# A change to a kernel

A Trainium2 kernel in raw Bass. Each change is traced through the code before it is run; then its result is given, and at the end why.

## The inputs

From the reference program:

~~~python
kernel_name = 'mk_conv_preact_d4_conv_nchw32_28bf94'
~~~

The reference program's inputs, by name, type and shape:

~~~text
x: float32 [16, 32, 128, 128]
L0_conv_A_a: float32 [128, 128]
L0_conv_A_m: float32 [128, 128]
L0_conv_beta: float32 [3]
L0_conv_W_add: float32 [128, 128]
L0_conv_W_mod: float32 [128, 128]
L0_conv_W1: float32 [128, 256]
L0_conv_b1: float32 [128]
L0_conv_w2: float32 [128]
L0_conv_b2: float32 [1]
L1_conv_offset_conv_w: float32 [18, 32, 3, 3]
L1_conv_offset_conv_b: float32 [18]
L1_conv_gn_offset_w: float32 [18]
L1_conv_gn_offset_b: float32 [18]
L1_conv_in_proj_w: float32 [36, 9]
L1_conv_conv1d_w: float32 [18, 4]
L1_conv_conv1d_b: float32 [18]
L1_conv_x_proj_w: float32 [33, 18]
L1_conv_dt_proj_w: float32 [18, 1]
L1_conv_dt_proj_b: float32 [18]
L1_conv_A_log: float32 [18, 16]
L1_conv_A_b_log: float32 [18, 16]
L1_conv_D_ssm: float32 [18]
L1_conv_out_proj_w: float32 [9, 18]
L1_conv_altho: float32 []
L1_conv_dsc_w: float32 [32, 32, 9, 1]
L1_conv_dsc_b: float32 [32]
L1_conv_gn_w: float32 [32]
L1_conv_gn_b: float32 [32]
L2_conv_weight: float32 [32, 32, 3, 3]
L2_conv_bias: float32 [32]
L3_conv_conv1_w: float32 [32, 160, 3, 3]
L3_conv_conv1_b: float32 [32]
L3_conv_conv2_w: float32 [32, 32, 3, 3]
L3_conv_conv2_b: float32 [32]
L3_conv_conv3_w: float32 [32, 32, 3, 3]
L3_conv_conv3_b: float32 [32]
L3_conv_conv4_w: float32 [32, 32, 3, 3]
L3_conv_conv4_b: float32 [32]
L3_conv_conv5_w: float32 [32, 32, 3, 3]
L3_conv_conv5_b: float32 [32]
L3_conv_conv6_w: float32 [32, 32, 3, 3]
L3_conv_conv6_b: float32 [32]
L3_conv_conv7_w: float32 [32, 32, 3, 3]
L3_conv_conv7_b: float32 [32]
L3_conv_deconv1_w: float32 [32, 32, 2, 2]
L3_conv_deconv1_b: float32 [32]
L3_conv_deconv2_w: float32 [32, 32, 2, 2]
L3_conv_deconv2_b: float32 [32]
L3_conv_deconv3_w: float32 [32, 32, 2, 2]
L3_conv_deconv3_b: float32 [32]
~~~

## The kernel

This version passes the check below. Parts that the changes do not touch are left out, as marked.

~~~python
from contextlib import ExitStack
import concourse.bass as bass
from concourse import mybir
F32 = mybir.dt.float32
BF16 = mybir.dt.bfloat16
ACT = mybir.ActivationFunctionType
ALU = mybir.AluOpType
AX = mybir.AxisListType
P = 128
T = 32
H = 128
W = 128
GROUPS = 16
EPS = 1e-5
class Memory:
    def __init__(self, nc, ctx, stage):
        self.nc, self.ctx, self.stage, self.sems = nc, ctx, stage, []
# ... lines 18 to 21 left out
    def sb(self, name, shape, dt=F32):
        return self.ctx.enter_context(self.nc.sbuf_tensor(f"{self.stage}_{name}", shape, dt))
    def bank(self, name, n=1, dt=F32):
        return self.ctx.enter_context(self.nc.psum_tensor(f"{self.stage}_{name}", [P, 512 * n], dt))
    def sem(self, name):
        self.sems.append(self.nc.alloc_semaphore(f"{self.stage}_{name}"))
        return self.sems[-1]
def at(first, n=1):
    return bass.ds(first, n)
def norm_table(nc, stage, x, table, pair_mean, B):
    C = x.shape[1]
    image = x.rearrange("b c h w -> b (c h w)").rearrange("b (p n) -> b p n", p=P)
    N = C * H * W // P
    CH = N // 512
    with ExitStack() as ctx:
        m = Memory(nc, ctx, stage)
        xt = m.sb("xt", [P, 2, N])
        parts = m.sb("parts", [P, B, CH, 6])
        aggr = m.sb("aggr", [P, B, 2])
        mv = m.sb("mv", [P, B, 2])
        gm = m.sb("gm", [P, B, 2])
        sq = m.sb("sq", [P, B])
        var = m.sb("var", [P, B])
        dev = m.sb("dev", [P, B])
        out = m.sb("out", [P, B, 2])
        pm = m.sb("pm", [P, P])
        eps = m.sb("eps", [P, 1])
# ... lines 49 to 52 left out
        block = ctx.enter_context(nc.Block())
        @block.sync
        def _(sp):
            sp.dma_start(pm[:, :], pair_mean).then_inc(s_pm, 16)
            with sp.Fori(0, B // 2) as j:
                for u in range(2):
                    sp.wait_ge(s_free, j * 2 + u + 1)
                    sp.dma_start(xt[:, u, :], image[at(j * 2 + u), :, :].rearrange("b p n -> p (b n)")).then_inc(s_load[u], 16)
            sp.wait_ge(s_tab, 2)
            sp.dma_start(table.rearrange("b p s -> p b s"), out[:, :, :]).then_inc(s_out, 16)
            sp.wait_ge(s_out, 16)
# ... lines 64 to 94 left out
        def _(pe):
            pe.wait_ge(s_pm, 16)
            pe.wait_ge(s_mv, 1)
            pe.matmul(ps[:, 0:2 * B], pm[:, :], mv[:, :, :].rearrange("p b s -> p (b s)"), start=True, stop=True).then_inc(s_mm, 1)
        @block.scalar
        def _(act):
            act.wait_ge(s_v, 3)
            act.activation(dev[:, :], var[:, :], ACT.Sqrt, bias=eps[:, 0:1]).then_inc(s_sqrt, 1)
MAKERS = "agvvvgvvagvvvgvvagvvvgvvagvvvgvv"
def layer0_maker(r):
    return MAKERS[r]
def layer0(nc, x, table, step_table, own_term, ident, aaT, amT, beta, waT, wmT, wuT, wvT, b1, w2, b2, out, B):
    G = 4
    N = B * T // G
    LAG = 1
    QB = 8
    R = 32
# ... lines 112 to 116 left out
    with ExitStack() as ctx:
        m = Memory(nc, ctx, "l0")
        idn = m.sb("idn", [P, P])
# ... lines 120 to 138 left out
        gn = m.sb("gn", [P, 2, 2, 2])
# ... lines 140 to 150 left out
        mx = m.sb("mx", [P, QB, 4, G, P])
# ... lines 152 to 157 left out
        ot = m.sb("ot", [P, 2, G, P])
# ... lines 159 to 161 left out
        w_in = m.sem("w_in")
        x_in = [m.sem("x_in0"), m.sem("x_in1")]
        stored = [m.sem("stored0"), m.sem("stored1")]
# ... lines 165 to 170 left out
        block = ctx.enter_context(nc.Block())
        @block.sync
        def _(sp):
            weights = ((idn[:, :], ident), (given[:, 0, :], aaT), (given[:, 1, :], amT), (given[:, 2, :], waT),
# ... lines 175 to 182 left out
            def load(i, u):
                sp.dma_start(xs[:, u, :, :], xg[at(i)].rearrange("i c t d -> (i c) t d")).then_inc(x_in[u], 16)
                sp.dma_start(gn[:, u, :, :], tg[at(i), :, 0, :].broadcast_to([P, 2, 2])).then_inc(x_in[u], 16)
                sp.dma_start(stp[:, u, :], step_table[at(i), :].broadcast_to([P, 1 + G])).then_inc(x_in[u], 16)
            def store(i, u):
                sp.wait_ge(out_ready, i + 1)
                sp.dma_start(og[at(i)].rearrange("i c t d -> (i c) t d"), ot[:, u, :, :]).then_inc(stored[u], 16)
# ... lines 190 to 236 left out
        def _(g):
# ... lines 238 to 269 left out
            def finish(i, u, pair):
                g.wait_ge(z_ready, i + 1)
                g.wait_ge(stored[u], pair * 16 + 16)
                g.tensor_tensor(ot[:, u, :, :], zs[:, :, :], xs[:, u, :, :], ALU.add).then_inc(out_ready, 1)
# ... lines 274 to 288 left out
        def _(act):
            act.wait_ge(beta_max, 1)
            act.activation(bex[:, :], bt[:, :], ACT.Exp, bias=bsm[:, 0:1]).then_inc(beta_exp, 1)
            act.wait_ge(w_in, 16 * 12)
# ... lines 293 to 295 left out
            def normalise(n, jn, un):
                act.wait_ge(x_in[un], jn * 48 + 48)
                for k in range(2):
                    ins = act.activation(h[:, un, 2 * k:2 * k + 2, :], xs[:, un, 2 * k:2 * k + 2, :], ACT.Identity,
                                         scale=gn[:, un, k, 0:1], bias=gn[:, un, k, 1:2])
                ins.then_inc(h_ready, 1)
# ... lines 302 to 304 left out
            def copy_projections(n, jn, un):
# ... lines 306 to 308 left out
                act.activation(puN[:, un, :, :], p_t[:, :], ACT.Identity, scale=-1.0, bias=nb1[:, 0:1]).then_inc(pu_ready, 1)
            def copy_corrections(n, jn, un):
                act.wait_ge(cor_done, n + 1)
                act.activation(cb[:, un, :], p_m[:, 0:G], ACT.Identity, scale=own[:, 0:1], bias=b2c[:, 0:1]).then_inc(cb_ready, 1)
# ... lines 313 to 315 left out
            def sigmoids(i, u):
                act.wait_ge(cb_ready, i + 1)
                act.wait_ge(dot_done, i * R + (R + QB))
                for t in range(G):
                    ins = act.activation(sg[:, t, :], p_s[:, 512 * u + P * t:512 * u + P * (t + 1)], ACT.Sigmoid,
                                         bias=cb[:, u, t:t + 1])
# ... lines 322 to 335 left out
            def group(i, u, following, before):
                act.wait_ge(pu_ready, i + 1)
                for r in range(R):
# ... lines 339 to 348 left out
                    if maker[r] == "a":
                        act.wait_ge(dot_done, i * R + (r + 1))
                        for q in range(4):
                            for t in range(G):
                                ins = act.activation(mx[:, r % QB, q, t, :], pv[:, u, t, :], ACT.Relu,
                                                     bias=puP[:, u, t, R * q + r:R * q + r + 1])
# ... lines 355 to 365 left out
        def _(pe):
            pe.wait_ge(w_in, 16 * 12)
# ... lines 368 to 396 left out
            def mix(i, u):
# ... lines 398 to 405 left out
            def group(i, u, following, before):
                for r in range(R):
                    pe.wait_ge({"v": max_by_v, "a": max_by_a, "g": max_by_g}[maker[r]], i * made_by[maker[r]] + maker[:r + 1].count(maker[r]))
                    for q in range(4):
                        ins = pe.matmul(p_s[R * q:R * (q + 1), 512 * u:512 * (u + 1)], w2z[:, 31 - r:63 - r],
                                        mx[:, r % QB, q, :, :].rearrange("p t v -> p (t v)"),
                                        start=r == 0, stop=r == R - 1, tile_position=(0, R * q))
                    ins.then_inc(dot_done, 1)
                    if before is not None and r == 7:
                        weighted_sums(i - 1, 1 - u)
                    if before is not None and r == 8:
                        mix(i - 1, 1 - u)
                    if r == 16:
                        modulation(i, u)
                    if following is not None and r == 16:
                        transposes(i + 1, 1 - u)
                    if following is not None and r == 22:
                        projections(i + 1, 1 - u)
                    if following is not None and r == 24:
                        pe.wait_ge(mT_ready, i + 1)
                        corrections(i + 1, 1 - u)
# ... lines 427 to 535 stand in the diff
NC = L // LC
HALO = 3
def sequences(nc, off, table, gw, gb, seq, B):
    HB = B // 2
    R = HB * K
    SEG = 8
    n_seg = NC // SEG
    rows = SEG * LC // W
    offk = off.rearrange("b c h w -> b c (h w)")
    tb = table.rearrange("b (c q) s -> b c q s", c=off.shape[1])
    with ExitStack() as ctx:
        m = Memory(nc, ctx, "l1s")
        shifts = m.sb("shifts", [R, 2, SEG * LC])
        fwd = m.sb("fwd", [R, 2, SEG * LC])
        bwd = m.sb("bwd", [R, 2, SEG * LC])
        tab = m.sb("tab", [R, 2, 2])
# ... lines 552 to 554 left out
        t_in, zeroed, sc_mul, sc_ready, tanh_done, flip_done = (m.sem(n) for n in "t_in zeroed sc_mul sc_ready tanh_done flip_done".split())
        offset_in = [m.sem("offset_in0"), m.sem("offset_in1")]
        stored = [m.sem("stored0"), m.sem("stored1")]
        block = ctx.enter_context(nc.Block())
# ... lines 559 to 564 left out
        def _(sp):
            for b in range(HB):
                part = slice(K * b, K * (b + 1))
                for hf in range(2):
                    sp.dma_start(tab[part, hf, :], tb[hf * HB + b, 0:K, 0, :]).then_inc(t_in, 16)
                sp.dma_start(wb[part, 0:1], gw.rearrange("(p a) -> p a", a=1)[0:K]).then_inc(t_in, 16)
                sp.dma_start(wb[part, 1:2], gb.rearrange("(p a) -> p a", a=1)[0:K]).then_inc(t_in, 16)
            for n, (hf, g) in enumerate(steps):
                u = n % 2
                if n >= 2:
                    sp.wait_ge(tanh_done, n - 1)
                for b in range(HB):
                    sp.dma_start(shifts[K * b:K * (b + 1), u, :], offk[hf * HB + b, 0:K, g * SEG * LC:(g + 1) * SEG * LC]).then_inc(offset_in[u], 16)
        @block.scalar
        def _(act):
            act.wait_ge(zeroed, 1)
# ... lines 581 to 584 left out
            for n, (hf, g) in enumerate(steps):
# ... lines 586 to 589 left out
                src = shifts[:, u, :].rearrange("p (h pair w) -> p h w pair", pair=2, w=W)
                dst = fwd[:, u, :].rearrange("p (h w pair) -> p h w pair", pair=2, w=W)
                act.activation(dst, src, ACT.Tanh, scale=sc[:, hf, 0:1], bias=sc[:, hf, 1:2]).then_inc(tanh_done, 1)
# ... lines 593 to 602 left out
        def _(v):
            v.memset(zero[:, :], 0.0).then_inc(zeroed, 1)
            v.wait_ge(t_in, 64 * HB)
            for hf in range(2):
                v.tensor_tensor(sc[:, hf, 0:1], tab[:, hf, 0:1], wb[:, 0:1], ALU.mult)
                v.scalar_tensor_tensor(out=sc[:, hf, 1:2], in0=tab[:, hf, 1:2], scalar=wb[:, 0:1], in1=wb[:, 1:2],
                                       op0=ALU.mult, op1=ALU.add).then_inc(sc_ready, 1)
            for n, (hf, g) in enumerate(steps):
                u = n % 2
                v.wait_ge(tanh_done, n + 1)
                if n >= 2:
                    v.wait_ge(stored[u], 64 * (n // 2) + (64 if u == 0 else 0))
                v.tensor_copy(bwd[:, u, :], fwd[:, u, ::-1]).then_inc(flip_done, 1)
# ... lines 616 to 625 left out
RUNS = 3
OPENS = tuple(place(c)[2] == 0 for c in range(D_IN))
CLOSES = tuple(not any(place(d)[:2] == place(c)[:2] for d in range(c + 1, D_IN)) for c in range(D_IN))
TILE_ROWS = 96
TAP_PARTS = ((0, 0, 0, 72), (0, 72, 0, 24), (1, 0, 24, 48), (1, 48, 0, 48), (2, 0, 48, 24), (2, 24, 0, 72))
def state_space(nc, seq, w_x, w_z, conv_rows, conv_b, w_dt, dt_rows, dt_b, w_b, w_c, a_log, keeps, d_skip, w_out,
                sel, sel_t, mixed, B):
    HB = B // 2
    R = HB * K
    NB = HB * D_STATE
# ... lines 636 to 640 left out
    with ExitStack() as ctx:
# ... lines 642 to 653 left out
        sl = m.sb("sl", [P, RUNS, NB])
        slt = m.sb("slt", [P, RUNS, 32])
        sq = m.sb("sq", [TILE_ROWS, 2, 3, LC])
# ... lines 657 to 675 left out
        py = m.bank("py")
        pr = m.bank("pr", 2)
        pu = m.bank("pu", 4)
        (w_load, w_ready, a_exp, a_ready, pp_full, pp_drained, ab, e3, lg_ready, dt_ready, dtu_ready,
         rates_done, inputs_done, exp_done, dbu_done, scan_done, carry_ready, hc_done, y_done, y1_done, y2_done) = (m.sem(n) for n in (
             "w_load w_ready a_exp a_ready pp_full pp_drained ab e3 lg_ready dt_ready dtu_ready "
             "rates_done inputs_done exp_done dbu_done scan_done carry_ready hc_done y_done y1_done y2_done").split())
        s_in = [m.sem("s_in0"), m.sem("s_in1")]
        a_in = [m.sem("a_in0"), m.sem("a_in1")]
        stored = [m.sem("stored0"), m.sem("stored1")]
        LOADS = 16 * len(TAP_PARTS)
        WEIGHTS = 13
        block = ctx.enter_context(nc.Block())
# ... lines 689 to 697 left out
        def _(sp):
            weights = ((wx, w_x), (wz, w_z), (crow, conv_rows), (wdt, w_dt), (drow, dt_rows), (wb, w_b), (wc, w_c), (wo, w_out), (sl, sel), (slt, sel_t))
            for dst, src in weights:
                sp.dma_start(dst[:], src).then_inc(w_load, 16)
            for n, src in enumerate((conv_b, dt_b, d_skip)):
                sp.dma_start(cols[:, n, :], src).then_inc(w_load, 16)
            def load(i, u):
                taps = (0, 1, 1, 2, 2, 3)
                rows = seq[at(i)].rearrange("i p n -> (i p) n")
                for tap, (tile, to, first, n) in zip(taps, TAP_PARTS):
                    sp.dma_start(sq[to:to + n, u, tile, :], rows[first:first + n, tap:tap + LC]).then_inc(s_in[u], 16)
# ... lines 709 to 711 left out
            def store(i, u, use):
                sp.wait_ge(pp_drained, use + 1)
                sp.dma_start(mixed[at(i)].rearrange("i p n -> (i p) n"), osb[:, u, :]).then_inc(stored[u], 16)
# ... lines 715 to 732 left out
        def _(pe):
# ... lines 734 to 766 left out
            def inputs_of(i, u, p, part):
                hf, q, run = place(2 * p + part)
                rows = slice(32 * q, 32 * q + 32)
                bank = 2 * ((u + p) % 2) + part
# ... lines 771 to 1044 left out
def tap_rows(nc, seq, mixed, cum, ident, altho, rows_out, B):
    HB = B // 2
    R = HB * K
    SEG = 4
# ... lines 1049 to 1055 left out
        idn = m.sb("idn", [P, R])
# ... lines 1057 to 1070 left out
        acc = m.bank("acc", 2 * SEG)
# ... lines 1072 to 1076 left out
        block = ctx.enter_context(nc.Block())
        steps = [(hf, g) for hf in range(2) for g in range(NSEG)]
        @block.sync
        def _(sp):
            sp.wait_ge(padded, 5)
            sp.dma_start(cm[0:R, :], cum).then_inc(w_load, 16)
            sp.dma_start(idn[:, :], ident[:, 0:R]).then_inc(w_load, 16)
            sp.dma_start(alt[:, :], altho.rearrange("(a n) -> a n", a=1).broadcast_to([P, 1])).then_inc(w_load, 16)
            for n, (hf, g) in enumerate(steps):
                u = n % 2
                if n >= 2:
                    sp.wait_ge(mm_done, n - 1)
                c = g * SEG
                fwd, bwd = hf * NC, (2 + hf) * NC
                view = lambda tile: tile[0:R, u, :].rearrange("p (c n) -> p c n", n=LC)
                sp.dma_start(view(f), seq[fwd + c:fwd + c + SEG, :, HALO:].rearrange("c p n -> p c n")).then_inc(s_in[u], 16)
                sp.dma_start(view(of), mixed[fwd + c + 1:fwd + c + 1 + SEG].rearrange("c p n -> p c n")).then_inc(s_in[u], 16)
                last = bwd + NC - c - SEG + 1
                sp.dma_start(view(ob), mixed[last:last + SEG].rearrange("c p n -> p c n")).then_inc(s_in[u], 16)
        @block.gpsimd
        def _(g):
            g.iota(base[:], pattern=[[2, SH // 2], [0, W], [1, 2]], base=0, channel_multiplier=0,
                   allow_small_or_imprecise_dtypes=True).then_inc(based, 1)
            for n, (hf, s) in enumerate(steps):
                u = n % 2
                here = slice(SH * s, SH * (s + 1))
                g.wait_ge(hi_ready, n + 1)
                g.wait_ge(y_ready, n + 1)
                if n >= 1:
                    g.wait_ge(r2_ready, n)
                g.tensor_tensor(r1[:], y[:, u], piece[:, 0, :, here], ALU.subtract).then_inc(r1_ready, 1)
                g.wait_ge(r1_ready, n + 1)
                g.wait_ge(mid_ready, n + 1)
                if n >= 1:
                    g.wait_ge(lo_ready, n)
                g.tensor_tensor(r2[:], r1[:], piece[:, 1, :, here], ALU.subtract).then_inc(r2_ready, 1)
# ... lines 1113 to 1141 left out
        def _(pe):
            pe.wait_ge(w_load, 48)
            pe.wait_ge(padded, 5)
            pe.wait_ge(wi_ready, 1)
            for n, (hf, g) in enumerate(steps):
                u = n % 2
                pe.wait_ge(s_in[u], 48 * (n // 2 + 1))
                if n >= 2:
                    pe.wait_ge(v1_ready, n - 1)
                backwards = ob[:, u, ::-1]
                for c in range(SEG):
                    out = acc[0:R, LC * (SEG * u + c):LC * (SEG * u + c + 1)]
                    sl = slice(LC * c, LC * (c + 1))
                    pe.matmul(out, cm[:, :], f[:, u, sl], start=True, stop=False)
                    pe.matmul(out, wi[:, :], of[:, u, sl], start=False, stop=False)
                    ins = pe.matmul(out, wi[:, :], backwards[:, sl], start=False, stop=True)
                ins.then_inc(mm_done, 1)
# ... lines 1159 to 1186 left out
def deform(nc, x, table, rows, row_weights, taps, dsc_b, gw, gb, ident, mean_all, out, B):
    S = W // 4
    UN = S * K
    M = UN // 2
    C = T
    KO = K * C
    RING = 16
    COLS = S + K - 1
    LEFT = 20
    GN = C // 4
# ... lines 1197 to 1231 left out
        wt = m_.sb("wt", [P, KO])
# ... lines 1233 to 1238 left out
        bias = m_.sb("bias", [P, 2])
        rwf = m_.sb("rwf", [2 * 32, P])
        rw = m_.sb("rw", [2 * 32, P], BF16)
        idn = m_.sb("idn", [P, P])
# ... lines 1243 to 1245 left out
        eps = m_.sb("eps", [P, 1])
# ... lines 1247 to 1252 left out
        res = m_.sb("res", [P, 2, C, W])
        xr = m_.sb("xr", [P, C, W])
        parts = m_.sb("parts", [P, GN, 6])
        sq = m_.sb("sq", [P, GN, 2])
        mv = m_.sb("mv", [P, 3, GN])
        gm = m_.sb("gm", [P, 3, GN])
# ... lines 1259 to 1262 left out
        var = m_.sb("var", [P, GN])
        dev = m_.sb("dev", [P, GN])
# ... lines 1265 to 1267 left out
        to = m_.sb("to", [P, C])
# ... lines 1269 to 1280 left out
        block = ctx.enter_context(nc.Block())
        n_zero, n_w = 4, 18
# ... lines 1283 to 1382 left out
            def transpose(b, s):
                pe.wait_ge(po_copied, b * S + (s + 1))
                at_ = 512 * (s % 2) + P
                pe.transpose(po[:, at_:at_ + P], osb[:, s % 2, :], idn[:, :]).then_inc(tr_done, 1)
# ... lines 1387 to 1586 left out
            def store(b, u, o):
                part = slice(HC * o, HC * (o + 1))
                g.dma_start(out[at(b), part].rearrange("b c h w -> (b h) c w"), res[:, u, part, :]).then_inc(stored, 16)
# ... lines 1590 to 1616 left out
def edges(nc, x, table, w_four, w_fifth, mean_four, mean_fifth, c_four, c_fifth, bias, out, B):
    C, WP = T, W + 2
    RB = 16
    NB = H // RB
    RC = 512 // W
    NCH = H // RC
    QR = H // 4
    NS = QR // RC
    with ExitStack() as ctx:
# ... lines 1626 to 1632 left out
        bc = m.sb("bc", [P, 1])
        gn = m.sb("gn", [3 * C, B, 2])
# ... lines 1635 to 1642 left out
        sq = m.sb("sq", [P, 2])
        mv = m.sb("mv", [P, 2, 2])
        gm = m.sb("gm", [P, 2, 2])
        ms = m.sb("ms", [P, 2])
        var = m.sb("var", [P, 2])
        dev = m.sb("dev", [P, 2])
# ... lines 1649 to 1660 left out
        block = ctx.enter_context(nc.Block())
# ... lines 1662 to 1698 left out
        def _(act):
            act.wait_ge(w_load, 16 * 13)
            act.wait_ge(zeroed, n_zero)
            with act.Fori(0, B) as b:
                def normalise(k):
                    u = k % 2
                    act.wait_ge(x_in[u], arrived(b, k))
                    act.wait_ge(op_done, b * NCH + (k * RB // RC + 1))
                    act.activation(xn[0:3 * C, u, :, 1:W + 1], xb[:, u], ACT.Identity, scale=gcur[:, 0:1], bias=gcur[:, 1:2]).then_inc(x_used, 1)
                    act.wait_ge(x_used, b * NB + (k + 3))
                    act.activation(xn[0:3 * C, u, :, 0:1], xn[0:3 * C, u, :, 2:3], ACT.Copy)
                    act.activation(xn[0:3 * C, u, :, W + 1:W + 2], xn[0:3 * C, u, :, W - 1:W], ACT.Copy).then_inc(xn_ready, 1)
# ... lines 1711 to 1736 left out
        def _(v):
# ... lines 1738 to 1743 left out
            with v.Fori(0, B) as b:
                v.tensor_scalar(gcur[:, :], gn[:, at(b), :].rearrange("p b s -> p (b s)"), 1.0, None, ALU.mult).then_inc(g_ready, 1)
                for ch in range(NCH):
# ... lines 1747 to 1749 left out
                    bank = slice(512 * (ch % 2), 512 * (ch % 2 + 1))
                    lo, hi = RC * ch, RC * (ch + 1)
                    cut = 1 if hi == H else 0
                    src = lambda part: p5[part, bank].rearrange("p (y x) -> p y x", x=W)
# ... lines 1754 to 1798 left out
        def _(pe):
            pe.wait_ge(w_load, 16 * 13)
            pe.wait_ge(zeroed, n_zero)
            with pe.Fori(0, B) as b:
# ... lines 1803 to 1818 left out
                for k in range(NS):
                    pe.wait_ge(pool_done, b * NS + (k + 1))
                    taps = [(c4[:, 3 * dy + dx, :], r4, dy, dx) for dy in range(3) for dx in range(3)]
                    taps += [(c5[:, dx, :], r5, 0, dx) for dx in range(3)]
                    for n, (w, src, dy, dx) in enumerate(taps):
                        for g in range(4):
                            r0 = QR * g + RC * k + dy
# ... lines 1826 to 1828 left out
def hourglass(nc, x, table, first, w_convs, w_deconvs, biases, out, B):
    IM = P // T
    NG = B // IM
# ... lines 1832 to 1851 left out
    with ExitStack() as ctx:
# ... lines 1853 to 1855 left out
        bias = m.sb("bias", [P, 9])
        gn = m.sb("gn", [P, NG, 2])
# ... lines 1858 to 1875 left out
        stored = [m.sem(f"stored{u}") for u in range(XB)]
        block = ctx.enter_context(nc.Block())
# ... lines 1878 to 1880 left out
        def _(sp):
            for dst, src in ((wc[:], w_convs), (wd[:], w_deconvs), (bias[:], biases)):
                sp.dma_start(dst, src).then_inc(w_load, 16)
            tb = table.rearrange("(g b) (c q) s -> b c g q s", b=IM, q=4)
            for b in range(IM):
                sp.dma_start(gn[T * b:T * (b + 1), :, :], tb[b, :, :, 0, :]).then_inc(w_load, 16)
            sp.wait_ge(zeroed, 6)
            with sp.Fori(0, NG) as g:
                sp.wait_ge(product_done, chunk_no(g, "conv3"))
                sp.dma_start(in2[:, 1:S1 + 1, 1:S1 + 1], fg[at(g), :, :].rearrange("g p (h w) -> (g p) h w", w=S1)).then_inc(in2_load, 16)
                with sp.Fori(0, NT // XB) as j:
                    for u in range(XB):
                        sp.wait_ge(out_ready, g * NT + j * XB + (u + 3))
                        sp.dma_start(og[at(g), :, at(RO * W * (j * XB + u), RO * W)].rearrange("g p n -> (g p) n"),
                                     xt[:, u].rearrange("p y x -> p (y x)")).then_inc(stored[u], 16)
            for u in range(XB):
                sp.wait_ge(stored[u], 16 * (NG * NT // XB + 1))
        @block.gpsimd
        def _(pool):
            with pool.Fori(0, NG) as g:
                with pool.Fori(0, NT // XB) as j:
                    for u in range(XB):
                        pool.wait_ge(stored[u], (g * (NT // XB) + j) * 16 + 16)
                        pool.dma_start(xt[:, u].rearrange("p y x -> p (y x)"),
                                       xg[at(g), :, at(RO * W * (j * XB + u), RO * W)].rearrange("g p n -> (g p) n")).then_inc(x_in[u], 16)
        @block.tensor
        def _(pe):
            pe.wait_ge(w_load, 16 * (3 + IM))
            pe.wait_ge(zeroed, 6)
# ... lines 1910 to 1912 left out
            def bank(name, u, n=512):
                first_column = 512 * ((first_chunk[name] + u) % BANKS)
                return ps[:, first_column:first_column + n]
# ... lines 1916 to 1921 left out
            def spread(g, name, k, src, rows, j, tap):
                bank_free(g, name, j * 4, tap)
                pe.matmul(bank(name, tap), wd[:, k, tap, :], src[:, at(j * rows, rows), :], start=True, stop=True).then_inc(product_done, 1)
# ... lines 1925 to 1965 left out
        def _(act):
            act.wait_ge(w_load, 16 * (3 + IM))
            act.wait_ge(zeroed, 6)
            def add_bias(g, name, i, u, dst, src, column):
                act.wait_ge(product_done, chunk_no(g, name, i) + (u + 1 + PRIMED))
                act.activation(dst, src, ACT.Identity, bias=bias[:, column:column + 1]).then_inc(act_took, 1)
            def places(tile, size):
                return tile[:, 1:size + 1, 1:size + 1].rearrange("p (h a) (w b) -> p a b h w", a=2, b=2)
            with act.Fori(0, NG) as g:
# ... lines 1975 to 2003 left out
                with act.Fori(0, NT // XB) as j:
                    for u in range(XB):
                        act.wait_ge(x_in[u], (g * (NT // XB) + j) * 16 + 16)
                        act.wait_ge(out_ready, g * NT + j * XB + (u + 1))
                        act.activation(ht[:, u % 2], xt[:, u], ACT.Identity, scale=gcur[:, 0:1], bias=gcur[:, 1:2]).then_inc(h_ready, 1)
        @block.vector
        def _(v):
            for i, (sem, n) in enumerate([(product_done, PRIMED), (act_took, BANKS), (dve_took, BANKS), (out_ready, 2)] + [(s, 16) for s in stored]):
                v.memset(most[:, 0, i:i + 1], 0.0).then_inc(sem, n)
            for tile in (in2, in3, in4, in5, in6, in7):
                v.memset(tile[:], 0.0).then_inc(zeroed, 1)
            v.wait_ge(w_load, 16 * (3 + IM))
            v.wait_ge(zeroed, 6)
            def pool(g, name, i, u, dst, src):
                v.wait_ge(product_done, chunk_no(g, name, i) + (u + 1 + PRIMED))
                v.tensor_reduce(dst, src, AX.XY, ALU.max).then_inc(dve_took, 1)
            squares = lambda a, size: a.rearrange("p (a dy x dx) -> p a x dy dx", dy=2, dx=2, x=size)
            with v.Fori(0, NG) as g:
                v.wait_ge(out_ready, g * NT + 2)
                v.tensor_scalar(gcur[:, :], gn[:, at(g), :].rearrange("p g s -> p (g s)"), 1.0, None, ALU.mult).then_inc(gcur_ready, 1)
# ... lines 2024 to 2026 left out
                v.tensor_scalar(in3[:, 1:S2 + 1, 1:S2 + 1], most[:, :, :], bias[:, 0:1], None, ALU.add).then_inc(in3_ready, 1)
# ... lines 2028 to 2033 left out
                v.tensor_scalar(in4[:, 1:S3 + 1, 1:S3 + 1], half.rearrange("p (h w) -> p h w", w=S3), bias[:, 1:2], None, ALU.add).then_inc(in4_ready, 1)
                with v.Fori(0, NT // XB) as j:
                    v.wait_ge(in4_ready, g + 1)
                    for u in range(XB):
                        v.wait_ge(h_ready, g * NT + j * XB + (u + 1))
                        rows = 512 // W
                        for c in range(RO // rows):
# ... lines 2041 to 2043 left out
                            v.scalar_tensor_tensor(out=part, in0=product("conv7", chunk), scalar=bias[:, 5:6], in1=part,
                                                   op0=ALU.add, op1=ALU.mult).then_inc(dve_took, 1)
                        v.wait_ge(dve_took, taken_before(g, "conv7", "v", j * 2 * XB) + (2 * u + 2 + BANKS))
                        v.tensor_tensor(xt[:, u], xt[:, u], ht[:, u % 2], ALU.add).then_inc(out_ready, 1)
def program(nc, a, out):
    B = a["x"].shape[0]
    def scratch(name, shape, dt=F32):
        return nc.dram_tensor(name, shape, dt).ap()
    x0 = a["x"]
    x1, x2, x3 = (scratch(f"x_after_{n}", x0.shape) for n in range(3))
    tables = [scratch(f"norm_table_{n}", [B, P, 2]) for n in range(5)]
    norm_table(nc, "n0", x0, tables[0], a["pair_mean"], B)
    layer0(nc, x0, tables[0], a["step_table"], a["own_term"], a["ident"], a["aaT"], a["amT"], a["beta"], a["waT"], a["wmT"], a["wuT"],
           a["wvT"], a["l0_b1"], a["l0_w2"], a["l0_b2"], x1, B)
    offsets = scratch("offsets", [B, T // 2, H, W])
    seq = scratch("seq", [4 * NC, B // 2 * K, HALO + LC])
# ... lines 2060 to 2067 stand in the diff
    tap_rows(nc, seq, mixed, a["cum"], a["ident"], a["altho"], rows, B)
# ... lines 2069 to 2077 stand in the diff
def block_diagonal(w, n):
    import numpy as np
    k, middle, m = w.shape[0], w.shape[1:-1], w.shape[-1]
    out = np.zeros((n, k, *middle, n, m), np.float32)
    for i in range(n):
        out[i, ..., i, :] = w
    return np.ascontiguousarray(out.reshape(n * k, *middle, n * m))
def pair_means(n):
    import numpy as np
    return block_diagonal(np.full((n, n), 1 / n, np.float32), P // n)
def stacked_conv(w):
    import numpy as np
    o, i = w.shape[:2]
# ... lines 2091 to 2096 stand in the diff
    w_in, conv, x_proj, dt = (I["L1_conv_" + name] for name in ("in_proj_w", "conv1d_w", "x_proj_w", "dt_proj_w"))
    rows = np.zeros((D_IN, 2), np.int64)
    for c in range(D_IN):
        half, quadrant, run = place(c)
        rows[c] = half, 32 * quadrant + n * run
    def spread(v):
        out = np.zeros((P, 2, *v.shape[1:]), np.float32)
        for c in range(D_IN):
            half, first = rows[c]
            out[first:first + n, half] = v[c]
        return out
    def from_channels(w):
        m = w.shape[1]
        out = np.zeros((P, 2, n, m), np.float32)
# ... lines 2111 to 2114 left out
        return out.reshape(P, 2, n * m)
# ... lines 2116 to 2129 left out
        half, first = rows[c]
# ... lines 2131 to 2154 left out
def edge_layout(I):
    import numpy as np
    C, f = T, np.float32
# ... lines 2158 to 2163 left out
    one = np.eye(C, dtype=f)
    w_four, w_fifth = np.zeros((P, 3, P), f), np.zeros((P, 3, 3 * C), f)
    for dy in range(3):
        for dx in range(3):
# ... lines 2168 to 2170 left out
            w_fifth[rows, dx] = np.tile(ops[4][dy, dx] * one, (1, 3))
# ... lines 2172 to 2177 left out
def hourglass_layout(I):
# ... lines 2179 to 2181 left out
    return dict(
        w_convs=np.stack([block_diagonal(I[c + "_w"].transpose(1, 2, 3, 0).reshape(T, 9, T), n) for c in convs], 1),
        w_deconvs=np.stack([block_diagonal(I[c + "_w"].transpose(0, 2, 3, 1).reshape(T, 4, T), n) for c in deconvs], 1),
        biases=np.stack([np.tile(I[c + "_b"], n) for c in convs + deconvs], 1))
def layout(I):
    import numpy as np
    B, G, L0, L1 = I["x"].shape[0], 4, "L0_conv_", "L1_conv_"
    T_ = lambda name: I[L0 + name].T
    one = np.eye(P, dtype=np.float32)
    own_term = np.array([[float(layer0_maker(p % len(MAKERS)) == "v")] for p in range(P)], np.float32)
    q = np.arange(B * T // G) % (T // G)
    step_table = np.concatenate([(q > 0)[:, None], 1 / (G * q[:, None] + np.arange(G) + 1)], 1).astype(np.float32)
    cum = np.zeros((K, K), np.float32)
    for k in range(K):
        for j in range(K):
            if K // 2 < j <= k or k <= j < K // 2:
                cum[j, k] = 1
    row_weights = np.ones((4, W), np.float32)
    row_weights[3] = -np.arange(W)
    used = T // GROUPS * ((K + 1) // 2)
# ... lines 2202 to 2216 stand in the diff
    import numpy as np
    import concourse.bacc as bacc
    from concourse.bass_utils import run_bass_kernel_spmd as run
    nc = bacc.Bacc("TRN2", target_bir_lowering=False, num_devices=1)
    arrays, aps = {}, {}
    for name, array in layout({name: np.asarray(v) for name, v in inputs.items()}).items():
        arrays[f"in_{name}_dram"] = array
        aps[name] = nc.dram_tensor(f"in_{name}_dram", array.shape, mybir.dt.from_np(array.dtype), kind="ExternalInput").ap()
    out = nc.dram_tensor("out_0_dram", arrays["in_x_dram"].shape, F32, kind="ExternalOutput").ap()
    program(nc, aps, out)
    return run(nc, [arrays], core_ids=[0]).results[0]["out_0_dram"]
~~~

## The check

Each version is built for the chip and then run in the instruction-level simulator with its race detector on. The run must end, and the outputs must be finite and agree with the reference within bounds. A version can fail by a data race, a semaphore race, a deadlock, NaN or inf, wrong values, a read of memory that it has not written, or a refusal by the build. The simulator fills memory that was never written with NaN and refuses most reads of bytes that still belong to an earlier tile.

## Change 1, to the kernel above

~~~diff
--- before.py
+++ after.py
@@ -427,109 +427,178 @@
             over_groups(pe, group)
             weighted_sums(N - 1, 1)
             mix(N - 1, 1)
-def conv_layer(nc, stage, x, table, weights, bias, out, B, residual):
+def conv_layer(nc, stage, x, table, weights, bias, one, mix, out, out_table, B, residual):
     C, WP = T, W + 2
     keep = out.shape[1]
-    QR = H // 4
+    S = 4
+    SR = H // S
+    SUB = SR // S
     RR = 512 // W
-    NS = QR // RR
+    RN = SUB // RR
+    q = P // keep
     with ExitStack() as ctx:
         m = Memory(nc, ctx, stage)
-        img = m.sb("img", [P, 2, H, WP])
-        gn = m.sb("gn", [3 * C, 2, 2])
-        wt = m.sb("wt", [P, 3, C])
+        raw = m.sb("raw", [P, 2, SR + 2, W])
+        img = m.sb("img", [P, 2, SR + 2, WP])
+        gn = m.sb("gn", [P, B, 2])
+        wt = m.sb("wt", [P, 9, C])
+        idn = m.sb("idn", [P, C])
+        mx = m.sb("mx", [P, P])
         bc = m.sb("bc", [P, 1])
-        res = m.sb("res", [P, 2, QR * W]) if residual else None
-        ot = m.sb("ot", [P, 2, QR * W])
-        acc = m.bank("acc", NS)
-        w_in, zeroed, norm_done, conv_done, evac_done = (m.sem(n) for n in ("w_in", "zeroed", "norm_done", "conv_done", "evac_done"))
+        eps = m.sb("eps", [P, 1])
+        ot = m.sb("ot", [P, 2, S, SUB, W])
+        parts = m.sb("parts", [P, B, S * RN, 6])
+        aggr = m.sb("aggr", [P, B, 2])
+        mv = m.sb("mv", [P, B, 2])
+        gm = m.sb("gm", [P, B, 2])
+        sq = m.sb("sq", [P, B])
+        var = m.sb("var", [P, B])
+        dev = m.sb("dev", [P, B])
+        tab = m.sb("tab", [P, B, 2])
+        acc = m.bank("acc", 2 * S)
+        (w_in, zeroed, norm_done, conv_done, evac_done, stat_done, ag_done, mv_ready, mean_done, gm_ready, var_ready, dev_ready, tab_ready,
+         tab_out) = (m.sem(n) for n in (
+             "w_in zeroed norm_done conv_done evac_done stat_done ag_done mv_ready mean_done gm_ready var_ready dev_ready tab_ready "
+             "tab_out").split())
         img_in = [m.sem("img_in0"), m.sem("img_in1")]
-        res_in = [m.sem("res_in0"), m.sem("res_in1")]
         stored = [m.sem("stored0"), m.sem("stored1")]
+        n_w = 11
         block = ctx.enter_context(nc.Block())
+        strip = lambda s: slice(C * s, C * (s + 1))
         @block.sync
         def _(sp):
-            sp.dma_start(wt[:, :, :], weights).then_inc(w_in, 16)
-            for g in range(4):
-                sp.dma_start(bc[C * g:C * (g + 1), :], bias.rearrange("(p a) -> p a", a=1)).then_inc(w_in, 16)
-            sp.wait_ge(zeroed, 2)
             def load(b, u):
-                for dy in range(3):
-                    lo, hi = max(0, 1 - dy), min(H, H + 1 - dy)
-                    part = slice(C * dy, C * (dy + 1))
-                    sp.dma_start(img[part, u, lo:hi, 1:W + 1],
-                                 x[at(b), :, lo + dy - 1:hi + dy - 1, :].rearrange("b c h w -> (b c) h w")).then_inc(img_in[u], 16)
-                    sp.dma_start(gn[part, u, :], table.rearrange("b (c q) s -> b c q s", c=C)[at(b), :, 0, :].rearrange("b c s -> (b c) s")).then_inc(img_in[u], 16)
-                if residual:
-                    for q in range(4):
-                        sp.dma_start(res[C * q:C * (q + 1), u, :],
-                                     x[at(b), :, QR * q:QR * (q + 1), :].rearrange("b c h w -> (b c) (h w)")).then_inc(res_in[u], 16)
-            def store(b, u):
-                sp.wait_ge(evac_done, b * NS + 2 * NS)
-                for q in range(4):
-                    sp.dma_start(out[at(b), :, QR * q:QR * (q + 1), :].rearrange("b c h w -> (b c) (h w)"),
-                                 ot[C * q:C * q + keep, u, :]).then_inc(stored[u], 16)
+                for s in range(S):
+                    lo, hi = max(0, SR * s - 1), min(H, SR * (s + 1) + 1)
+                    first = lo - (SR * s - 1)
+                    sp.dma_start(raw[strip(s), u, first:first + hi - lo, :],
+                                 x[at(b), :, lo:hi, :].rearrange("b c h w -> (b c) h w")).then_inc(img_in[u], 16)
+            tb = table.rearrange("b (c q) s -> c b q s", c=C)
+            for s in range(S):
+                sp.dma_start(gn[strip(s), :, :], tb[:, :, 0, :]).then_inc(w_in, 16)
             load(0, 0)
+            for dst, src in ((wt, weights), (idn, one), (mx, mix)):
+                sp.dma_start(dst[:], src).then_inc(w_in, 16)
+            for s in range(S):
+                sp.dma_start(bc[strip(s), :], bias.rearrange("(p a) -> p a", a=1)).then_inc(w_in, 16)
             load(1, 1)
             with sp.Fori(0, B // 2 - 1) as j:
                 for u in range(2):
+                    sp.wait_ge(norm_done, j * 2 + u + 1)
+                    sp.wait_ge(conv_done, (j * 2 + u) * RN + RN)
+                    load(j * 2 + u + 2, u)
+            sp.wait_ge(tab_ready, 2)
+            sp.dma_start(out_table.rearrange("b (c q) s -> c b q s", q=q)[:, :, 0, :], tab[0:keep, :, :]).then_inc(tab_out, 16)
+            sp.wait_ge(tab_out, 16)
+        @block.gpsimd
+        def _(g):
+            def store(b, u):
+                g.wait_ge(evac_done, b * RN + 3 * RN)
+                for k in range(S):
+                    g.dma_start(out[at(b)].rearrange("b c (s k r) w -> k (b c) s (r w)", s=S, k=S)[k],
+                                ot[C * k:C * k + keep, u].rearrange("p s r w -> p s (r w)")).then_inc(stored[u], 16)
+            with g.Fori(0, B // 2) as j:
+                for u in range(2):
                     store(j * 2 + u, u)
-                    load(j * 2 + u + 2, u)
             for u in range(2):
-                store(B - 2 + u, u)
-            for u in range(2):
-                sp.wait_ge(stored[u], (B // 2 + 1) * 64)
+                g.wait_ge(stored[u], (B // 2 + 1) * 64)
         @block.scalar
         def _(act):
-            with act.Fori(0, B // 2) as j:
-                for u in range(2):
-                    act.wait_ge(img_in[u], j * 96 + 96)
-                    def norm(part, rows):
-                        v = img[part, u, rows, 1:W + 1]
-                        return act.activation(v, v, ACT.Identity, scale=gn[part, u, 0:1], bias=gn[part, u, 1:2])
-                    norm(slice(C, 2 * C), slice(0, 1))
-                    norm(slice(2 * C, 3 * C), slice(0, 1))
-                    norm(slice(0, 2 * C), slice(H - 1, H))
-                    for k in range(NS):
-                        ins = norm(slice(0, 3 * C), slice(max(1, k * H // NS), min(H - 1, (k + 1) * H // NS)))
-                    ins.then_inc(norm_done, 1)
+            act.wait_ge(w_in, 16 * n_w)
+            act.wait_ge(zeroed, 2)
+            def normalise(b, j, u):
+                act.wait_ge(img_in[u], j * 64 + 64)
+                act.wait_ge(conv_done, b * RN)
+                def norm(part, rows):
+                    return act.activation(img[part, u, rows, 1:W + 1], raw[part, u, rows, :], ACT.Identity,
+                                          scale=gn[part, at(b), 0:1].rearrange("p b s -> p (b s)"), bias=gn[part, at(b), 1:2].rearrange("p b s -> p (b s)"))
+                norm(slice(C, 2 * C), slice(0, 1))
+                norm(slice(2 * C, P), slice(0, 1))
+                norm(slice(0, 2 * C), slice(SR + 1, SR + 2))
+                norm(slice(2 * C, 3 * C), slice(SR + 1, SR + 2))
+                norm(slice(0, P), slice(1, SR + 1)).then_inc(norm_done, 1)
+            def evacuate(b, j, u):
+                act.wait_ge(stored[u], j * 64 + 64)
+                act.wait_ge(stat_done, b * RN)
+                for r in range(RN):
+                    act.wait_ge(conv_done, b * RN + (2 * RN + r + 1))
+                    act.activation(ot[:, u, :, RR * r:RR * (r + 1), :].rearrange("p s r w -> p s (r w)"),
+                                   acc[:, 512 * S * r:512 * S * (r + 1)].rearrange("p (s n) -> p s n", s=S),
+                                   ACT.Identity, bias=bc[:, 0:1]).then_inc(evac_done, 1)
+            normalise(0, 0, 0)
+            with act.Fori(0, B // 2 - 1) as j:
+                normalise(j * 2 + 1, j, 1)
+                evacuate(j * 2, j, 0)
+                normalise(j * 2 + 2, j + 1, 0)
+                evacuate(j * 2 + 1, j, 1)
+            normalise(B - 1, B // 2 - 1, 1)
+            evacuate(B - 2, B // 2 - 1, 0)
+            evacuate(B - 1, B // 2 - 1, 1)
+            act.wait_ge(var_ready, 1)
+            act.activation(dev[:, :], var[:, :], ACT.Sqrt, bias=eps[:, 0:1]).then_inc(dev_ready, 1)
         @block.tensor
         def _(pe):
-            pe.wait_ge(w_in, 80)
+            pe.wait_ge(w_in, 16 * n_w)
+            taps = [(dy, dx) for dy in range(3) for dx in range(3)]
             with pe.Fori(0, B // 2) as j:
                 for u in range(2):
-                    pe.wait_ge(norm_done, j * 2 + u + 1)
-                    for k in range(NS):
-                        pe.wait_ge(evac_done, j * (2 * NS) + (u * NS + k + 1))
-                        for dx in range(3):
-                            for q in range(4):
-                                r0 = QR * q + RR * k
-                                ins = pe.matmul(acc[C * q:C * (q + 1), 512 * k:512 * (k + 1)], wt[:, dx, :],
-                                                img[:, u, r0:r0 + RR, dx:dx + W], start=dx == 0, stop=dx == 2,
-                                                tile_position=(0, C * q))
+                    pe.wait_ge(norm_done, j * 2 + (u + 1))
+                    for r in range(RN):
+                        pe.wait_ge(evac_done, j * 2 * RN + (u * RN + r + RN + 1))
+                        for n, (dy, dx) in enumerate(taps):
+                            for s in range(S):
+                                for k in range(S):
+                                    r0 = SUB * k + RR * r + dy
+                                    ins = pe.matmul(acc[strip(k), 512 * (S * r + s):512 * (S * r + s + 1)], wt[strip(s), n, :],
+                                                    img[strip(s), u, r0:r0 + RR, dx:dx + W], start=n == 0,
+                                                    stop=n == len(taps) - 1 and not residual, tile_position=(C * s, C * k))
+                        if residual:
+                            for s in range(S):
+                                for k in range(S):
+                                    r0 = SUB * k + RR * r + 1
+                                    ins = pe.matmul(acc[strip(k), 512 * (S * r + s):512 * (S * r + s + 1)], idn[strip(s), :],
+                                                    raw[strip(s), u, r0:r0 + RR, :], start=False, stop=True, tile_position=(C * s, C * k))
                         ins.then_inc(conv_done, 1)
+            pe.wait_ge(mv_ready, 1)
+            pe.wait_ge(evac_done, B * RN + 2 * RN)
+            pe.matmul(acc[:, 0:2 * B], mx[:, :], mv[:, :, :].rearrange("p b s -> p (b s)"), start=True, stop=True).then_inc(mean_done, 1)
         @block.vector
         def _(v):
-            v.memset(img[:, 0, :, :], 0.0).then_inc(zeroed, 1)
-            v.memset(img[:, 1, :, :], 0.0).then_inc(zeroed, 1)
-            v.memset(ot[:, 0, 1:2], 0.0).then_inc(evac_done, NS)
-            v.memset(ot[:, 0, 2:3], 0.0).then_inc(stored[0], 64)
-            v.memset(ot[:, 1, 0:1], 0.0).then_inc(stored[1], 64)
-            v.wait_ge(w_in, 80)
+            for u in range(2):
+                v.memset(img[:, u], 0.0).then_inc(zeroed, 1)
+            v.memset(eps[:, :], EPS).then_inc(evac_done, 2 * RN)
+            v.memset(var[:, :], 0.0).then_inc(conv_done, 2 * RN)
+            v.memset(dev[:, :], 0.0).then_inc(stat_done, 2 * RN)
+            v.memset(sq[:, :], 0.0).then_inc(stored[0], 64)
+            v.memset(gm[:, :, :], 0.0).then_inc(stored[1], 64)
             with v.Fori(0, B // 2) as j:
                 for u in range(2):
-                    v.wait_ge(stored[u], j * 64 + 64)
-                    if residual:
-                        v.wait_ge(res_in[u], j * 64 + 64)
-                    for k in range(NS):
-                        v.wait_ge(conv_done, j * (2 * NS) + (u * NS + k + 1))
-                        sl = slice(512 * k, 512 * (k + 1))
-                        if residual:
-                            ins = v.scalar_tensor_tensor(out=ot[:, u, sl], in0=acc[:, sl], scalar=bc[:, 0:1], in1=res[:, u, sl],
-                                                         op0=ALU.add, op1=ALU.add)
-                        else:
-                            ins = v.tensor_scalar(ot[:, u, sl], acc[:, sl], bc[:, 0:1], None, ALU.add)
-                        ins.then_inc(evac_done, 1)
+                    for r in range(RN):
+                        v.wait_ge(evac_done, j * 2 * RN + (u * RN + r + 1 + 2 * RN))
+                        for s in range(S):
+                            ins = v.bn_stats(parts[:, at(j * 2 + u), S * r + s, :].rearrange("p b s -> p (b s)"),
+                                             ot[:, u, s, RR * r:RR * (r + 1), :].rearrange("p r w -> p (r w)"))
+                        ins.then_inc(stat_done, 1)
+            v.wait_ge(stat_done, B * RN + 2 * RN)
+            for b in range(B):
+                ins = v.bn_aggr(aggr[:, b, :], parts[:, b, :, :].rearrange("p k s -> p (k s)"))
+            ins.then_inc(ag_done, 1)
+            v.wait_ge(ag_done, 1)
+            v.tensor_copy(mv[:, :, 0], aggr[:, :, 0])
+            v.tensor_tensor(sq[:, :], aggr[:, :, 0], aggr[:, :, 0], ALU.mult).then_inc(ag_done, 1)
+            v.wait_ge(ag_done, 2)
+            v.tensor_tensor(mv[:, :, 1], sq[:, :], aggr[:, :, 1], ALU.add).then_inc(mv_ready, 1)
+            v.wait_ge(mean_done, 1)
+            v.tensor_copy(gm[:, :, :], acc[:, 0:2 * B].rearrange("p (b s) -> p b s", s=2)).then_inc(gm_ready, 1)
+            v.wait_ge(gm_ready, 1)
+            v.tensor_tensor(sq[:, :], gm[:, :, 0], gm[:, :, 0], ALU.mult).then_inc(gm_ready, 1)
+            v.wait_ge(gm_ready, 2)
+            v.tensor_tensor(var[:, :], gm[:, :, 1], sq[:, :], ALU.subtract).then_inc(var_ready, 1)
+            v.wait_ge(dev_ready, 1)
+            v.reciprocal(tab[:, :, 0], dev[:, :]).then_inc(tab_ready, 1)
+            v.wait_ge(tab_ready, 1)
+            v.scalar_tensor_tensor(out=tab[:, :, 1], in0=gm[:, :, 0], scalar=-1.0, in1=tab[:, :, 0],
+                                   op0=ALU.mult, op1=ALU.mult).then_inc(tab_ready, 1)
 K = 9
 L = H * W
 LC = 512
@@ -2060,8 +2129,7 @@
     mixed = scratch("mixed", [4 * NC + 1, B // 2 * K, LC])
     rows = scratch("rows", [3, B * K, L], BF16)
     norm_table(nc, "n1", x1, tables[1], a["pair_mean"], B)
-    conv_layer(nc, "l1o", x1, tables[1], a["w_offset"], a["b_offset"], offsets, B, False)
-    norm_table(nc, "n1o", offsets, tables[2], a["pair_mean_half"], B)
+    conv_layer(nc, "l1o", x1, tables[1], a["w_offset"], a["b_offset"], a["one_strips"], a["mean_strips"], offsets, tables[2], B, False)
     sequences(nc, offsets, tables[2], a["gn_offset_w"], a["gn_offset_b"], seq, B)
     state_space(nc, seq, a["w_x"], a["w_z"], a["conv_rows"], a["conv_b"], a["w_dt"], a["dt_rows"], a["dt_b"], a["w_b"], a["w_c"],
                 a["a_log"], a["keeps"], a["d_skip"], a["w_out"], a["sel"], a["sel_t"], mixed, B)
@@ -2069,9 +2137,8 @@
     deform(nc, x1, tables[1], rows, a["row_weights"], a["taps"], a["dsc_b"], a["l1_gn_w"], a["l1_gn_b"], a["ident"],
            a["mean_all"], x2, B)
     norm_table(nc, "n2", x2, tables[3], a["pair_mean"], B)
-    conv_layer(nc, "l2", x2, tables[3], a["w_l2"], a["b_l2"], x3, B, True)
+    conv_layer(nc, "l2", x2, tables[3], a["w_l2"], a["b_l2"], a["one_strips"], a["mean_strips"], x3, tables[4], B, True)
     pooled = scratch("pooled", [B, T, H // 2, W // 2])
-    norm_table(nc, "n3", x3, tables[4], a["pair_mean"], B)
     edges(nc, x3, tables[4], a["w_four"], a["w_fifth"], a["mean_four"], a["mean_fifth"], a["c_four"], a["c_fifth"], a["b_conv1"],
           pooled, B)
     hourglass(nc, x3, tables[4], pooled, a["w_convs"], a["w_deconvs"], a["biases"], out, B)
@@ -2091,6 +2158,12 @@
     out = np.zeros((P, 3, T), np.float32)
     out[:3 * i, :, :o] = w.transpose(2, 1, 3, 0).reshape(3 * i, 3, o)
     return out
+def strip_conv(w):
+    import numpy as np
+    o, i = w.shape[:2]
+    out = np.zeros((T, 9, T), np.float32)
+    out[:i, :, :o] = w.transpose(1, 2, 3, 0).reshape(i, 9, o)
+    return np.tile(out, (P // T, 1, 1))
 def state_space_layout(I, B):
     import numpy as np
     n, N = B // 2, D_STATE
@@ -2202,15 +2275,16 @@
     b_offset = np.zeros(T, np.float32)
     b_offset[:used] = I[L1 + "offset_conv_b"][:used]
     a = dict(
-        x=I["x"], pair_mean=pair_means(P // GROUPS), pair_mean_half=pair_means(2 * P // GROUPS), step_table=step_table, own_term=own_term, ident=one,
+        x=I["x"], pair_mean=pair_means(P // GROUPS), one_strips=np.tile(np.eye(T, dtype=np.float32), (P // T, 1)),
+        mean_strips=np.tile(pair_means(2)[:T, :T], (P // T, P // T)) * (T / P), step_table=step_table, own_term=own_term, ident=one,
         aaT=T_("A_a"), amT=T_("A_m"), beta=I[L0 + "beta"], waT=T_("W_add"), wmT=T_("W_mod"), wuT=T_("W1")[P:], wvT=T_("W1")[:P],
         l0_b1=I[L0 + "b1"], l0_w2=I[L0 + "w2"], l0_b2=I[L0 + "b2"],
-        w_offset=stacked_conv(I[L1 + "offset_conv_w"][:used]), b_offset=b_offset,
+        w_offset=strip_conv(I[L1 + "offset_conv_w"][:used]), b_offset=b_offset,
         gn_offset_w=I[L1 + "gn_offset_w"], gn_offset_b=I[L1 + "gn_offset_b"],
         cum=block_diagonal(cum, B // 2), altho=I[L1 + "altho"].reshape(1), row_weights=row_weights,
         taps=I[L1 + "dsc_w"][:, :, :, 0].transpose(1, 2, 0).reshape(T, K * T), dsc_b=I[L1 + "dsc_b"],
         l1_gn_w=I[L1 + "gn_w"], l1_gn_b=I[L1 + "gn_b"], mean_all=pair_means(P),
-        w_l2=stacked_conv(I["L2_conv_weight"]), b_l2=I["L2_conv_bias"], b_conv1=I["L3_conv_conv1_b"],
+        w_l2=strip_conv(I["L2_conv_weight"]), b_l2=I["L2_conv_bias"], b_conv1=I["L3_conv_conv1_b"],
         **state_space_layout(I, B), **edge_layout(I), **hourglass_layout(I))
     return {name: np.ascontiguousarray(v) for name, v in a.items()}
 def kernel(**inputs):
~~~

### Trace

1. Hunks in order.
- `conv_layer` body: new signature; buffers `raw`, `img`, `ot`, `parts`, `mv`, `tab` and others. `acc` stays at 8 banks. Semaphores `conv_done`, `evac_done`, `stat_done`, `stored` are primed by VectorE memsets. Loads are on sync, stores on gpsimd, evacuation on ScalarE, and statistics on VectorE.
- `program`: two `norm_table` calls go away. `conv_layer` writes `tables[2]` and `tables[4]` itself.
- `strip_conv` is new. `layout` gains `one_strips` and `mean_strips`, and switches `w_offset` and `w_l2`.

2. Constants: S = 4, SR = 32, SUB = 8, RR = 4, RN = 2. `raw` is 2·34·128·4 = 34816 bytes, `img` 2·34·130·4 = 35360 and `ot` 2·4·8·128·4 = 32768. That is less than the removed 133120-byte `img` plus `ot`. `acc` takes 8 banks of 2 KiB, exactly the 16 KiB per partition. Space closes.

3. Do two row tiles write one PSUM bank? The output column is `512 * (S * r + s)` with `tile_position=(C * s, C * k)`. Bank 4r+s is written by row tile s only, and k picks the quadrant. The Trainium skill's PSUM page warns about different row tiles in one bank, and that is avoided. `start=n == 0` opens one group per bank and quadrant. Each output is 4·128 = 512 fp32, one bank. In the residual case the stop moves to the identity matmul. Accumulation closes.

4. Are halo rows of `raw` read unwritten? For s = 0, lo = 0 and first = 1, so row 0 of strip 0 is empty. For s = 3, row 33 is empty. The norms for row 0 cover partitions 32:64 and 64:128, and those for row 33 cover 0:64 and 64:96. `norm(slice(0, P), slice(1, SR + 1))` covers rows 1 to 32. The missing rows in `img` stay zero from the memset, ordered by `zeroed` ≥ 2. Residual reads use rows 1 to 32 of `raw`, all loaded. This closes.

5. Weights count: 4 `gn` + 3 + 4 `bc` = 11 = `n_w`. Stores: 4 DMAs of 16 per image, and `stored` is primed at 64. The final wait of (B/2+1)·64 matches.

6. Values of `conv_done`. VectorE primes it with `.then_inc(conv_done, 2 * RN)`, so 4. Image b finishes at 4 + 2(b+1). `evacuate` waits for `b * RN + (2 * RN + r + 1)`: image 0 waits for 5 and 6, which is right. PE waits for `evac_done` ≥ 3, 4 for image 0, primed at 4. For image 1 it waits for 5, 6, met by ScalarE's evacuation of image 0. Progress closes, with no cycle visible.

7. Is `img[:, u]` safe on reuse? `normalise(b)` waits for `conv_done` ≥ `b * RN`. For b = 2 that is 4, the primed value, while image 0 ends at 6. The wait alone is two short. But ScalarE runs `evacuate(0)` before `normalise(2)`, and that waited for `conv_done` ≥ 6. In general `evacuate(b-2)` precedes `normalise(b)` on the same engine. `img` closes through that earlier wait.

8. Is `ot[:, u]` safe against the statistics reads? `evacuate(b)` waits `act.wait_ge(stat_done, b * RN)`. `stat_done` is primed at 4, and image 0's two increments bring it to 6. For b = 2 the wait is 4, met by priming alone. `stored[0]` ≥ 128 orders the gpsimd stores of image 0, not VectorE's `bn_stats`. Does PE carry the order? It waits on `norm_done` and `evac_done`, and neither comes after `stat_done`. So ScalarE's write of `ot[:, 0]` for image 2 and VectorE's `bn_stats` read of image 0 have no ordering path. Middle trip b = 4: the wait is 8, image 1's stats complete at 8, and image 2's at 10. The same gap. It needs more than two images. `hourglass` groups 4 images, so B ≥ 4 and the gap is real. In timing VectorE is normally far ahead, so the bytes may come out right, but the two accesses remain unordered.

9. Is `raw[:, u]` safe against the next load? Sync waits `norm_done` ≥ `j * 2 + u + 1` and `conv_done` ≥ `(j * 2 + u) * RN + RN`, then runs `load(j * 2 + u + 2, u)`. First trip: `norm_done` ≥ 1 and `conv_done` ≥ 2. Priming gives 4, so only `norm_done` holds the load. PE starts image 0 on the same `norm_done` ≥ 1. With `residual` True (stage "l2") its identity matmuls read `raw[strip(s), u, r0:r0 + RR, :]` after the 9·16 tap matmuls of each r. The load of image 2 into `raw[:, 0]` is free to start before those reads. Full protection would need 6, and the wait asks for 2.

10. Does another wait cover step 9? Second trip, b = 1: `conv_done` ≥ 4 is primed too, so `raw[:, 1]` has the same fault. Middle trip b = 2: `norm_done` ≥ 3 and `conv_done` ≥ 6, while image 2 completes at 10. `normalise(2)` follows `evacuate(0)`, which proves image 0 only. Last trip b = B−3: the same lag. No line orders the DMA write after the PE read. In stage "l1o" `residual` is False and `raw` is read only by ScalarE, so `norm_done` suffices there. In "l2" the race is close in time as well, since load and tap matmuls start together.

11. Semaphore side: is VectorE's +4 on `conv_done` ordered before PE's increments? PE waits for `evac_done` ≥ 3, raised by the `eps` memset, one instruction before the `var` memset that primes `conv_done`. `norm_done` depends on `zeroed`, earlier still. So sync's first wait, ≥ 2, can in principle be met by VectorE's 4 or by PE's two increments. In time the small memset ends long before ScalarE has normalised five pieces. It is a weaker suspicion, but it stays open.

12. Table tail: `bn_aggr` follows `stat_done` ≥ B·RN + 4, and `mv` goes through PE with `mv_ready`. `acc[:, 0:2 * B]` is rewritten only after `evac_done` ≥ B·RN + 4, when all evacuations are done. `dev` is read after `dev_ready`, and `tab[:, :, 0]` after `tab_ready` ≥ 1. `mean_strips` averages channel pairs over four strips with factor 1/8. For 16 kept channels q = 8, and `sequences` reads index 0 of q, which is written. The four strips hold equal pixel counts, so the average is right. This closes.

13. Weighing. No build refusal, deadlock or unwritten read appears. Two data races follow from waits that were not raised by the priming of 2·RN: `ot` in both stages (write against `bn_stats`), met first in "l1o", and `raw` in "l2" (DMA against the residual matmuls), which could also give wrong sums. The `conv_done` priming order ranks below them. The forecast is a report of unordered accesses to the same SBUF bytes.

Verdict before the run: it fails with a data race (chance of passing: 5 in 100).

### Result

The version failed with a semaphore race.

~~~text
SemaphoreRace: PE (I-3291) increments semaphore 103:l1o_conv_done from 5 to 6 and is not ordered after SP (I-42190)'s wait for it >= 2, which can be met by DVE (I-3599) (incremented it to 4) and also by this update: on hardware the wait may pass after either.
~~~

## Trying a fix

Step 11 found it: SP (I-42190)'s first `conv_done` wait, >= 2, can be met by DVE (I-3599)'s 4 or by PE, whose update 5 to 6 (I-3296 in neither order) follows neither. The patch puts the priming ahead of `zeroed`; steps 8 and 9 name the counts also mended.

~~~diff
--- before.py
+++ after.py
@@ -486,5 +486,5 @@
                 for u in range(2):
                     sp.wait_ge(norm_done, j * 2 + u + 1)
-                    sp.wait_ge(conv_done, (j * 2 + u) * RN + RN)
+                    sp.wait_ge(conv_done, (j * 2 + u) * RN + 3 * RN)
                     load(j * 2 + u + 2, u)
             sp.wait_ge(tab_ready, 2)
@@ -509,5 +509,5 @@
             def normalise(b, j, u):
                 act.wait_ge(img_in[u], j * 64 + 64)
-                act.wait_ge(conv_done, b * RN)
+                act.wait_ge(conv_done, b * RN + RN)
                 def norm(part, rows):
                     return act.activation(img[part, u, rows, 1:W + 1], raw[part, u, rows, :], ACT.Identity,
@@ -520,5 +520,5 @@
             def evacuate(b, j, u):
                 act.wait_ge(stored[u], j * 64 + 64)
-                act.wait_ge(stat_done, b * RN)
+                act.wait_ge(stat_done, b * RN + RN)
                 for r in range(RN):
                     act.wait_ge(conv_done, b * RN + (2 * RN + r + 1))
@@ -565,6 +565,4 @@
         @block.vector
         def _(v):
-            for u in range(2):
-                v.memset(img[:, u], 0.0).then_inc(zeroed, 1)
             v.memset(eps[:, :], EPS).then_inc(evac_done, 2 * RN)
             v.memset(var[:, :], 0.0).then_inc(conv_done, 2 * RN)
@@ -572,4 +570,6 @@
             v.memset(sq[:, :], 0.0).then_inc(stored[0], 64)
             v.memset(gm[:, :, :], 0.0).then_inc(stored[1], 64)
+            for u in range(2):
+                v.memset(img[:, u], 0.0).then_inc(zeroed, 1)
             with v.Fori(0, B // 2) as j:
                 for u in range(2):
~~~

With the priming memsets ahead of `zeroed`, every PE increment follows the 4 through `norm_done`. SP then waits for 6 before it reloads image 0's `raw`, and evacuation of image 2 waits for `stat_done` 6. Each count is reached by work on image b-2 or earlier in the chain, so no cycle appears. No space is added. The remaining risk is a second fault in later stages that this one hid. Chance of passing: 82 in 100.

The patched version stopped with an error in the simulator.

~~~text
RuntimeError: Attempt to update semaphore #116 l1o_stored0 in software dma but it must start at 0 and instead its value is 64
~~~

### A second try, on top of the first

The run no longer reports the `conv_done` race, so another fault that it hid now shows. `l1o_stored0` (#116) is 64 when gpsimd's first software DMA would update it, and it must be 0. The 64 comes from `v.memset(sq[:, :], 0.0).then_inc(stored[0], 64)`; `gm` primes `stored[1]` alike. Change 1 moved the stores from sync to gpsimd and kept the priming. The Trainium skill's DMA page also asks for 0 at first DMA use. Both memsets can go, since `sq` and `gm` are written before they are read. Each image adds 4 * 16 = 64, so evacuation number j of a slot needs j * 64 and the final wait needs B // 2 * 64. Keeping the stores on gpsimd preserves the change's division of work.

~~~diff
--- before.py
+++ after.py
@@ -502,5 +502,5 @@
                     store(j * 2 + u, u)
             for u in range(2):
-                g.wait_ge(stored[u], (B // 2 + 1) * 64)
+                g.wait_ge(stored[u], B // 2 * 64)
         @block.scalar
         def _(act):
@@ -519,5 +519,5 @@
                 norm(slice(0, P), slice(1, SR + 1)).then_inc(norm_done, 1)
             def evacuate(b, j, u):
-                act.wait_ge(stored[u], j * 64 + 64)
+                act.wait_ge(stored[u], j * 64)
                 act.wait_ge(stat_done, b * RN + RN)
                 for r in range(RN):
@@ -568,6 +568,4 @@
             v.memset(var[:, :], 0.0).then_inc(conv_done, 2 * RN)
             v.memset(dev[:, :], 0.0).then_inc(stat_done, 2 * RN)
-            v.memset(sq[:, :], 0.0).then_inc(stored[0], 64)
-            v.memset(gm[:, :, :], 0.0).then_inc(stored[1], 64)
             for u in range(2):
                 v.memset(img[:, u], 0.0).then_inc(zeroed, 1)
~~~

Both `stored` semaphores now start at 0 and only gpsimd's DMAs raise them. The first evacuation of each slot waits for 0, and its store follows through `evac_done`; image 2 waits for 64, which is image 0's four DMAs. All three uses of the count drop by 64 together, so no deadlock arises. Values of the new strip layout and the later stages have not yet been seen to pass, which is the main risk. Chance of passing: 85 in 100.

The patched version passed the check.

The run confirms both repairs together, in the simulator and not on a chip. The first try writes "(I-3296 in neither order)", but the message names PE (I-3291). It credits "steps 8 and 9" with the counts, while `normalise`'s is in step 7. In "l1o" the load into a slot of `raw` now also waits until PE has finished the image before it in that slot, although `norm_done` alone is enough there.

## Why change 1 failed

The message's rule decides: an increment that a wait does not count, but that can also meet it, must be ordered after the wait or after the increments that it counts. Before the change PE alone raised `conv_done`, so this question did not arise.

The second fault has its own rule, from the simulator's error: a semaphore that a software DMA updates must start at 0. Before the change sync issued the stores, so VectorE's priming of `stored` was accepted.

In "l1o" only ScalarE reads `raw`, and `norm_done` covers that, so by the code the reported pair harms nothing on a chip. The same weak wait in "l2" lets a DMA overwrite `raw` under the residual matmuls, a real hazard; not run.

The trace in hindsight. Step 11 found the reported pair, then called it "a weaker suspicion" because the memset is short. Duration is not an order. Step 13 kept it below the data races, so the verdict named a data race where the run reported a semaphore race. The ambiguous wait belongs to image 0's PE work, while the `ot` conflict needs ScalarE to reach image 2.

Step 5 counted `stored` correctly, priming included, but did not ask whether a semaphore raised by gpsimd's DMAs may be primed at all. The first try kept that priming and met the error.

The arithmetic in steps 8 to 10 holds. The patched version makes evacuation wait for `b * RN + RN`, which is 6 for image 2: 4 primed plus image 0's two. Its `3 * RN` holds the load until PE has finished the image.

To carry over. When a semaphore is primed by one engine and incremented by another, check that each increment which an early wait does not count, but which can also meet it, is ordered after that wait or after the increments that it counts. Rank such a pair by the trip on which it occurs, not by how short the priming instruction is. When DMAs move to gpsimd, check also that their semaphores start at 0.
